# A change to a kernel

A Trainium2 kernel in Tile. Each change is traced through the code before it is run; then its result is given, and at the end why.

## The inputs

From the reference program:

~~~python
kernel_name = 'mk_xattn_seq_d1_seqx_r2_da25b8'
~~~

The reference program's inputs, by name, type and shape:

~~~text
x: float32 [4, 2048, 512]
ctx_1024: float32 [4, 77, 512]
mask_BxSxS2_bk1: bool [4, 2048, 77]
L0_xattn_wq: float32 [512, 512]
L0_xattn_wk: float32 [512, 512]
L0_xattn_wv: float32 [512, 512]
L0_xattn_wo: float32 [512, 512]
L0_xattn_gamma: float32 [512]
L0_xattn_beta: float32 [512]
~~~

## The kernel

This version passes the check below.

~~~python
import contextlib
from contextlib import ExitStack
import concourse.bass as bass
import concourse.tile as tile
from concourse import mybir
from concourse._compat import with_exitstack
F32 = mybir.dt.float32
F32R = mybir.dt.float32r
BF16 = mybir.dt.bfloat16
U8 = mybir.dt.uint8
AF = mybir.ActivationFunctionType
ALU = mybir.AluOpType
AX = mybir.AxisListType
PSUM = bass.MemoryType.PSUM
P = 128
D = 512
H = 16
HD = 32
NK = 77
TAIL_K = 19
NK2 = NK + TAIL_K
NP = H // 2
PW = 160
GH = 4
NG = H // GH
KW = 4 * NK + D
HEADS = [GH * g + j for j in range(GH) for g in range(NG)]
NC_D = D // P
BLK = 256
GRP = 2 * BLK
PLACES = []
for b in range(4):
    cuts = sorted({0, NK - TAIL_K, NK} | ({48} if b < 3 else set()) | {k for k in range(NK) if (b * NK + k) % P == 0})
    for k0, k1 in zip(cuts, cuts[1:]):
        PLACES += [(b, k0, k1, a) for a in ((None,) if k0 < NK - TAIL_K else (0, 1))]
MASKED = -3.38e38
EPS = 1.0e-5
WARM = 9
SR = 64
NPB = 3
KSCALE = 1.0 / HD**0.5
LAST = 56
ORDER = """
E l0 l2 R1 R0 R3 C2 C0 C1 C3 g5 A0 A1 A3 A2 H2 p i3 g4 i2 S0 I2 j2 S1 T0.1 e0.1 T0.2 H0 T0.0 j3 e0.0 T1.0 T0.3 e0.2
T1.1 Q4 T1.2 e0.3 F0 T1.3 I0 e1.2 r0 n0 S2 q4 e1.0 S3 T2.3 T2.0 Q7 N Y0 x1 Q5 i5 F1 e1.1 F3 R2 e1.3 j5 i4 t0 T2.2 r1
F2 n1 e2.2 g6 T3.3 T3.0 T3.2 T2.1 j4 t1 P0.3s P0.2s P0.0s P0.5s e3.3 Q6 q6 G0 q7 B0 B2 e2.0 G3 G1 D0 e2.1 q5 e3.2 T3.1
P0.9s e2.3 r2 e3.1 e3.0 i6 G2 g7 P0.10s P0.11s S4 T4.3 e4.3 P0.7s T4.2 P0.8s i7 e4.2 B1 r3 Z1.s T4.0 e4.0 n2 T4.1 t2
Z0.s Q10 P0.4s n3 t3 P0.6s D2 P0.1s Z3.s S6 T6.2 T6.0 j6 D1 T6.3 P1.3s q10 T6.1 e4.1 r4 P1.0s P1.5s Q9 q9 e6.0 S5 T5.2
T5.0 e6.1 P1.2s P1.1s P1.8s j7 Q14 Z16.s P1.6s n4 t4 S7 Z2.s T7.3 e5.2 e6.3 e6.2 e7.3 T7.0 e7.0 T7.2 T5.3 T5.1 r6
P1.11s T7.1 e7.1 e7.2 q14 P1.10s P1.9s P1.7s P1.4s Q8 q8 Q11 q11 r7 Q13 n6 t6 e5.3 e5.1 e5.0 S9 T9.0 n7 T9.3 t7 r5 n5
V1 a1.1 a1.0 b1.0 x0 g8 i8 j8 g9 b1.1 T9.1 V0 a0.1 T9.2 Z8.s b0.1 x3 Z15.s O2 L1 i9 x2 S8 P3.6s P3.2s P3.8s j9 t5 e9.1
a0.0 b0.0 e9.2 e9.0 +2 T8.3 e8.3 T8.1 e8.1 =24.8 T8.0 e8.0 s2 T8.2 O3 +3 s3 q13 v1 P3.10s Z14.s P3.0s O0 P3.7s P3.9s
P3.1s Z4.s P3.5s e9.3 S10 T10.2 +0 Y1 Z13.s P3.4s x4 T10.3 e8.2 P3.11s P2.7s P2.8s P3.3s T10.1 e10.3 r9 k3 e10.1 T10.0
e10.0 e10.2 r8 n8 f3 P2.5s P2.6s n9 )3 Z5.s P2.4s O1 +1 Q15 q15 s1 t8 Q12 q12 S11 T11.2 T11.1 e11.2 T11.3 e11.3 k2 V3
S12 a3.0 a3.1 s0 v0 k0 P2.1s P2.9s f2 r10 n10 t9 P2.10s P2.3s P2.11s P2.0s P2.2s g11 b3.0 T12.2 Z9.s w3 e11.1 e12.2
i11 j11 b3.1 Z11.s x7 f0 P4.0s P4.1s P4.9s P4.5s P4.8s g10 x5 P4.3s Q18 T12.1 q18 T12.0 T12.3 e12.3 T11.0 e11.0 P4.6s
x6 P4.4s O7 +7 S13 t10 s7 r11 n11 T13.2 T13.3 V2 a2.0 T13.0 P4.11s T13.1 P4.10s P4.7s P4.2s a2.1 b2.1 t11 P5.5s )2 k1
f1 Q19 O6 P5.3s P5.2s P5.10s P5.4s e12.0 S14 T14.1 T14.3 e12.1 r12 n12 T14.0 T14.2 b2.0 +6 s6 P5.9s w2 g12 e13.2 P5.0s
i10 j10 q19 P5.6s P5.8s t12 Q17 q17 Q16 )0 e13.0 e13.3 e14.2 e13.1 r13 n13 v3 )1 S15 T15.2 T15.3 e14.3 P5.11s P5.7s
=16.8 V4 a4.0 L2 P5.1s T15.0 q16 g13 w0 T15.1 t13 P6.9s O5 +5 e14.1 e14.0 r14 x8 S16 s5 k6 f6 T16.0 T16.1 T16.3 w1 n14
T16.2 t14 O4 P6.2s P6.0s P6.3s Q21 q21 i12 e15.2 a4.1 k7 f7 j12 )7 +4 b4.0 b4.1 x11 P6.7s P6.10s Q22 q22 e15.0 e15.1
i13 e15.3 e16.3 e16.1 P6.8s r15 n15 e16.2 S17 T17.2 g14 P6.6s V5 a5.0 a5.1 e17.2 T17.1 T17.0 T17.3 x9 P6.5s s4 t15
P7.2s P6.1s P6.4s b5.0 P7.10s S18 T18.3 P6.11s e16.0 r16 O9 +9 T18.2 Q20 T18.0 q20 O8 +8 P7.1s s9 v2 e17.0 k5 s8 P7.6s
)6 j13 n16 t16 T18.1 e17.1 e18.2 e18.3 e17.3 r17 f5 v4 k9 n17 P7.5s w6 g15 P7.7s P7.9s Z6.s P7.0s )5 P7.11s f9 )9 S19
T19.3 T19.0 T19.2 Q23 q23 Q25 q25 V6 T19.1 t17 b5.1 S20 T20.2 T20.3 e18.0 e18.1 r18 P7.4s T20.0 w7 n18 k8 e19.0 i14
O11 a6.1 b6.1 T20.1 a6.0 b6.0 e19.3 x10 P7.8s P7.3s t18 O10 w9 P8.5s P8.2s P8.9s +11 P8.1s w5 e19.1 e19.2 r19 P8.0s
s11 +10 k4 n19 e20.3 s10 v5 e20.1 S21 T21.1 P8.11s x13 x12 f8 )8 P8.6s P8.3s P8.10s V7 a7.1 e20.0 a7.0 t19 Z7.s P8.8s
P9.4s T21.2 P9.2s Q24 q24 b7.0 P9.10s e21.1 i15 P9.9s Z10.s P9.5s e20.2 P8.7s P8.4s w8 T21.0 T21.3 j14 O12 P9.6s S22
T22.0 +12 T22.3 k10 k11 r20 n20 T22.2 T22.1 P9.0s O13 +13 P9.7s P9.11s e22.0 g17 s13 e21.2 e22.1 e21.0 P9.8s Z12.s
e21.3 P9.3s s12 v6 j15 b7.1 e22.2 Q26 x14 q26 t20 Q27 q27 r21 n21 S23 T23.3 T23.0 T23.1 g16 P9.1s e22.3 r22 V8 a8.1
b8.1 k13 e23.0 x15 a8.0 f4 t21 e23.3 e23.1 T23.2 e23.2 S24 T24.2 e24.2 T24.1 )4 b8.0 Q29 i17 n22 T24.3 f10 i16 )10 q29
T24.0 t22 f13 )13 e24.0 O14 +14 r23 e24.1 s14 S25 T25.0 T25.3 e25.3 n23 j16 T25.1 x16 O16 +16 e25.1 O15 +15 t23 s15 v7
O17 S26 T26.3 j17 e24.3 k15 T26.0 T25.2 P10.8s P10.4s r24 n24 V9 P10.7s P10.2s T26.1 k14 P10.0s w10 P10.6s P10.5s w13
P10.9s x17 P10.11s w4 +17 P10.1s P10.10s a9.1 b9.1 P10.3s e26.3 P11.5s s17 a9.0 e25.2 e25.0 T26.2 P11.3s P11.8s P11.7s
P11.1s P11.4s s16 v8 e26.0 k17 b9.0 f15 x19 P11.10s P11.2s Q28 q28 Q31 q31 g18 r25 n25 t24 P11.11s k12 g19 f17 k16 f16
)15 Q30 e26.1 q30 S27 T27.2 T27.3 T27.1 e27.2 V10 T27.0 e27.0 x18 e26.2 a10.1 t25 S28 T28.1 T28.2 f11 )11 r26 n26
P11.6s T28.0 P11.0s )17 P11.9s T28.3 w15 O19 +19 a10.0 b10.0 t26 P12.8s P12.0s P12.9s P12.3s w11 Q33 e27.3 P12.2s
P12.5s e28.1 e27.1 r27 f14 n27 b10.1 i19 i18 P12.7s O18 +18 s18 S29 T29.0 s19 v9 e28.2 w17 V11 a11.1 a11.0 T29.3 e28.3
b11.0 x23 P12.10s e28.0 k18 j18 t27 P12.4s x20 T29.2 e29.2 P12.1s O20 +20 O21 P13.8s P12.11s P13.5s P13.1s P12.6s
T29.1 P13.3s e29.1 e29.3 )14 w14 P13.2s s20 S30 j19 )16 T30.1 b11.1 T30.0 r28 n28 T30.3 e29.0 r29 e30.1 e30.0 k19
T30.2 e30.2 Q35 q35 Q32 q32 t28 S31 T31.1 T31.3 e31.3 T31.0 P13.0s q33 P13.9s x21 +21 w16 f18 n29 t29 T31.2 Q34 g20
P13.7s f19 )19 f12 e30.3 =40.8 q34 s21 O23 +23 )12 i20 j20 e31.2 =32.8 V12 a12.1 b12.1 a12.0 S32 T32.0 e32.0 T32.3 g21
P13.4s Q37 v10 k21 r30 n30 P13.11s P13.6s q37 T32.2 T32.1 P13.10s b12.0 x24 w19 O22 x22 +22 e31.0 s22 P14.1s e31.1 r31
s23 t30 S33 P14.2s T33.3 T33.0 P14.5s x25 P14.6s e32.3 k20 V13 w12 P14.0s a13.0 a13.1 e32.1 )18 g22 P14.11s P14.3s
e33.0 i21 x26 P14.7s f21 P14.9s n31 t31 f20 )20 P14.8s O25 T33.2 +25 O24 P14.4s P14.10s e33.2 e32.2 T33.1 e33.1 +24
P15.10s S34 T34.0 T34.2 e34.2 )21 s25 r32 T34.3 s24 Q39 q39 b13.1 e34.3 e33.3 P15.6s P15.7s j21 n32 v12 k24 w20 v11
k25 k23 T34.1 e34.1 e34.0 Q36 t32 r33 q36 b13.0 Q38 q38 w21 P15.2s P15.1s P15.8s P15.5s P15.4s P15.11s P15.0s S35
T35.2 T35.1 T35.0 P15.9s x27 P15.3s k22 V14 a14.1 a14.0 g23 n33 t33 P16.4s P16.7s f24 S36 T36.2 T36.1 P16.10s P16.8s
T36.3 r34 b14.1 f25 T36.0 e35.2 e35.0 e36.1 T35.3 )24 w24 P16.2s )25 n34 t34 O27 +27 P16.11s P16.6s w18 Q40 q40 O26
+26 S37 T37.2 T37.1 x29 T37.0 b14.0 P16.0s P16.9s f22 )22 e35.1 i22 e35.3 f23 )23 i23 r35 n35 j22 s27 V15 s26 v13 t35
T37.3 w22 P16.1s e36.0 x28 e37.1 e36.3 e36.2 P16.3s Q43 q43 e37.2 e37.0 a15.1 e37.3 r36 O29 k26 S38 T38.2 T38.0 T38.3
T38.1 e38.1 e38.0 P16.5s P17.1s P17.2s P17.6s O28 +29 +28 s28 s29 P17.7s g24 n36 r37 t36 j23 b15.1 a15.0 b15.0 v14
P17.0s f26 Q41 q41 n37 e38.2 P17.10s P17.8s P17.4s k27 w23 x31 k28 Q42 q42 S39 T39.2 P17.5s w25 T39.1 T39.3 e38.3 f27
k29 i24 P17.11s V16 a16.0 t37 j24 e39.3 r38 b16.0 n38 x30 P17.3s P17.9s S40 T40.3 T40.1 T39.0 e40.3 e39.1 P18.10s
P18.11s P18.8s P18.3s x32 P18.2s )26 P18.1s P18.6s P18.9s x33 O30 +30 s30 T40.0 O31 +31 t38 Q47 T40.2 a16.1 e39.0
e39.2 r39 n39 f28 s31 v15 b16.1 e40.2 e40.0 f29 )29 )28 S41 T41.3 e40.1 e41.3 T41.2 t39 V17 g25 T41.0 a17.1 T41.1
e41.2 L3 P18.4s P18.7s Q45 r40 w26 P18.5s b17.1 P18.0s P19.6s g27 n40 w28 P19.8s q47 Q44 q44 k31 f31 k30 f30 a17.0 i25
j25 S42 T42.1 P19.0s P19.1s P19.7s O33 e41.1 e41.0 )27 T42.0 T42.2 T42.3 e42.3 b17.0 O32 r41 +33 e42.0 s33 t40 S43 +32
e42.2 P19.9s P19.10s T43.2 P19.3s x34 w29 T43.0 P19.11s P19.2s T43.3 g26 x35 P19.5s P19.4s e42.1 T43.1 r42 n41 n42 s32
v16 t41 e43.3 V18 a18.0 a18.1 Q46 Q50 )31 =48.8 e43.1 e43.0 q46 q45 P20.5s i27 j27 P20.3s S44 P20.1s P20.9s x38 w27
q50 b18.0 P20.10s P20.7s T44.1 T44.0 x37 w31 T44.2 t42 O34 k33 T44.3 f33 e43.2 i26 k32 e44.0 e44.1 S45 T45.0 r43
P20.2s P20.6s T45.1 e45.1 P20.4s e44.2 T45.3 e45.3 +34 s34 Q48 O35 b18.1 q48 +35 s35 T45.2 e44.3 j26 r44 n43 t43 )30
f32 v17 n44 e45.2 )33 k35 P20.11s w30 Q51 V19 e45.0 P20.0s k34 a19.1 S46 T46.3 T46.2 T46.0 e46.0 P20.8s P21.9s e46.2
e46.3 )32 T46.1 e46.1 Q49 b19.1 f34 )34 r45 t44 f35 )35 S47 T47.1 T47.0 e47.1 =56.8 P21.0s n45 q49 O36 x36 g29 i29
a19.0 +36 q51 T47.2 T47.3 r46 n46 j29 O37 +37 s37 b19.0 P21.7s P21.3s P21.6s t45 s36 P21.4s e47.3 e47.2 e47.0 S48
T48.2 T48.1 w34 x39 P21.11s g28 P21.1s r47 P21.8s V20 a20.0 b20.0 P21.2s e48.2 v18 w33 k37 P21.5s n47 P21.10s x40
P22.5s P22.1s f37 )37 k36 e48.1 w32 P22.0s P22.3s O39 +39 T48.3 s39 O38 T48.0 +38 s38 v19 t47 P22.6s P22.10s Q54 q54
P22.4s f36 )36 a20.1 e48.0 i28 j28 t46 k39 f39 )39 S49 V21 x41 P22.9s w37 P22.2s P22.11s e48.3 P23.5a a21.1 b20.1
P23.2s k38 f38 T49.0 r48 n48 w36 P23.11a T49.1 e49.1 e49.0 P22.8s Q53 T49.3 e49.3 b21.1 q53 T49.2 e49.2 a21.0 g30
P22.7s O40 P23.6s +40 S50 x43 T50.2 T50.0 e50.0 P23.3s T50.3 e50.3 s40 b21.0 O41 +41 s41 v20 )38 g31 P23.9s x42 T50.1
e50.1 r49 P23.10s n49 e50.2 k40 f40 )40 k41 P23.1s P23.4s t48 x45 Q52 q52 P23.8s P23.7s Q55 q55 S51 T51.3 e51.3 T51.1
T51.2 r50 n50 V22 a22.0 a22.1 P23.0a i31 j31 t49 e51.1 P24.10a S52 T52.0 T52.2 e51.2 e52.2 T52.1 T52.3 b22.0 f41 )41
O43 +43 T51.0 w40 w38 P24.2s P24.9a P24.1a P24.0s P24.11s t50 b22.1 e51.0 e52.3 e52.0 P24.6s O42 r51 n51 P24.7s s43
+42 w39 P24.4s S53 T53.0 s42 v21 T53.3 e53.0 P24.3a x44 i30 V23 a23.0 j30 P24.5s t51 P25.6s P25.4s w35 P24.8s T53.2
T53.1 e52.1 e53.1 r52 n52 b23.0 k43 f43 e53.3 k42 x47 P25.2s P25.8s Q59 O45 +45 s45 q59 x49 S54 T54.0 P25.0s T54.2
P25.9s P25.5s e53.2 e54.0 e54.2 T54.3 )43 P25.3g w43 P25.1s O44 +44 s44 x46 a23.1 v22 Q58 t52 f42 S55 T55.3 r53 n53
k44 k45 T55.1 e54.3 T54.1 e54.1 T55.2 e55.2 P25.10a q58 T55.0 P25.7a Q56 Q57 V24 a24.0 e55.1 t53 q57 q56 S56 b23.1 O47
)42 f44 )44 T56.0 T56.2 x58 w42 a24.1 b24.1 w44 r54 T56.1 T56.3 +47 b24.0 s47 P26.5s P25.11s P26.3s P26.4g e55.3 e56.0
f45 )45 P26.8g P26.6g P26.1s O46 e55.0 r55 +46 s46 n54 t54 O49 +49 x59 P26.0s x61 P26.7g S57 T57.1 T57.0 e56.1 T57.2
x48 e56.3 w45 e56.2 r56 v23 k46 P26.11s P26.10g T57.3 V25 P26.9a P26.2a w41 x57 x63 x53 e57.0 n55 t55 P27.5s S58
P27.6s T58.2 a25.0 e57.3 e57.2 e57.1 n56 P27.9s P27.8g T58.0 a25.1 e58.0 f46 P27.1g )46 Q60 k47 P27.0s w46 x50 x60 q60
b25.0 P27.11g r57 n57 T58.3 T58.1 e58.1 e58.2 t56 e58.3 Q62 S59 T59.3 s49 T59.1 T59.2 q62 P27.10g x62 e59.3 P27.4a O48
+48 r58 s48 b25.1 f47 P27.3g T59.0 P27.2g t57 P27.7a Q61 q61 )47 w47 e59.2 Q63 q63 v24 k48 k49 V26 a26.0 b26.0 n58
P28.4g x52 P28.0s S60 T60.3 T60.1 P28.10g x51 x55 P28.5s P28.1s T60.2 f49 P28.6g P28.3g P28.2g e59.0 e59.1 r59 n59 f48
P28.7g a26.1 b26.1 P28.11a T60.0 t58 O50 +50 V27 e60.1 e60.2 e60.3 P28.8s S61 T61.3 T61.0 T61.2 )49 e60.0 t59 O51 +51
T61.1 P28.9a a27.1 r60 s51 e61.3 b27.1 e61.2 s50 O52 P29.8s P29.5s S62 T62.1 T62.0 P29.9s e61.0 T62.3 P29.10s P29.11a
e61.1 r61 P29.2s a27.0 P29.6s P29.4g P29.3g P29.7g +52 b27.0 O53 +53 P29.0g n60 t60 P29.1g x56 e62.0 x54 v25 k51 T62.2
e62.3 k50 w49 e62.1 V28 a28.1 a28.0 n61 t61 P30.8s f51 )48 w48 P30.5g P30.3g f50 S63 T63.1 T63.2 T63.3 T63.0 b28.1
e62.2 e63.1 P30.2a r62 n62 )51 P30.6s P30.0s P30.4s P30.1s b28.0 P30.9s P30.11s P30.10s O55 O54 V29 +54 s53 +55 s52
v26 t62 P30.7s U62.11s U62.5g e63.0 e63.3 a29.1 b29.1 U62.0s U62.6s e63.2 a29.0 h63.1 h63.0 m63.0 m63.1 U62.7s k52
b29.0 O57 &57 ~57 U62.3s U62.9s U62.2s O56 s55 s54 U62.10a t63 U63.1s U63.2s y57 U63.4s O59 &59 V30 a30.0 a30.1 f52
v27 ~59 U63.8g &56 s56 y56 U62.8a U63.0s U63.7g U62.4a U63.3g U63.6g b30.0 b30.1 U62.1s U63.10g U63.9a k54 U63.5s
U63.11s O58 &58 s58 y58 u56 u59 y59 )52 w52 u58 O61 &61 z59 u57 z57 z58 w57 O60 k55 f55 k53 w59 &60 z56 ~61 y61 W62
c62 d62 f54 u61 z61 )55 W63 X63 w51 w56 w58 )54 w54 ~60 y60 u60 )50 c63 d63 f53 z60 w60 w55 w61 w50 O62 &62 s62 u62
y62 O63 s63 )53 w53 z62 w62 u63 y63 z63 w63
"""
ALONE = {int(w[1:]) for w in ORDER.split() if w[0] in "u@"}
SLOTS = {
    "mm": (
        "5012367450123456702315467023614372546310642574032165070153462705627345064723517024635120462314507614"
        "2304312567025341025430167234501453701274301560147325614530716354027146325410637250463421573064213075"
        "1320764137601264710267045312604123576201746217450632471427635142367052065732410637247652043102653706"
        "2534705632015436205461720302176203651724631250467315462753406127034207364512063742103747063217453162"
        "7405361276524134527106345610273260715627341073426501375064"
    ),
    "q": "1010101010101010",
    "xth": "10101010101010101",
    "xtl": "10101010101010101",
    "xtf": "010101010101010110101010101010",
    "PT": "10100101010101010101010101010101011",
    "B": "0101011010101010101010101010101010",
    "AH": "1001010101010101010101010101010101",
    "AL": "1001010101010101010101010101010101",
    "o": "765401234567215640520163527645132045173620154730264705316407215",
    "nm": "0120120121021021021021021021021021021021021021021021021021021021",
    "sum": "0120120121021021021021021021021021021021021021021021021021021021",
    "ri": "0120120120102102102102102102102102102102102102102102102102102102",
    "st": "012012012012012012012012012012012012012012012012012012012012",
    "mv": "0120120120120102102102102102",
    "rn": "0120121020120120120120120120",
    "mb": "0101",
    "m8": "0000",
}
@with_exitstack
def xattn_layernorm(
    ctx: ExitStack,
    tc: tile.TileContext,
    x: bass.AP,
    xT: bass.AP,
    xT0: bass.AP,
    kin: bass.AP,
    mask: bass.AP,
    wq: bass.AP,
    wv: bass.AP,
    wo: bass.AP,
    gamma: bass.AP,
    beta: bass.AP,
    out: bass.AP,
):
    nc = tc.nc
    NB = mask.shape[0]
    TPB = mask.shape[2]
    NT = NB * TPB
    NBLK = NT // 2
    ctx.enter_context(tc.manual_schedule())
    const = ctx.enter_context(tc.tile_pool(name="const", bufs=1))
    sb = ctx.enter_context(tc.tile_pool(name="sb", bufs=1))
    tiny = ctx.enter_context(tc.tile_pool(name="tiny", bufs=1))
    ps = ctx.enter_context(tc.tile_pool(name="ps", bufs=1, space=PSUM))
    slots = {tag: iter(places) for tag, places in SLOTS.items()}
    def buf(shape, dtype, tag, name):
        pool = tiny if shape[-1] <= H else sb
        return pool.tile(shape, dtype, tag=tag + next(slots[tag]), name=name)
    def once(held, key, shape, dtype, tag):
        if key not in held:
            held[key] = buf(shape, dtype, tag, f"{tag}_{key}")
        return held[key]
    def bank(name):
        return ps.tile([P, 512], F32, tag="mm" + next(slots["mm"]), name=name)
    const.tile([P, 96], F32, name="pad")
    wqh = const.tile([P, NC_D, D], F32R, name="wqh")
    wql = const.tile([P, NC_D, D], F32R, name="wql")
    woh = const.tile([P, NC_D, D], F32R, name="woh")
    wol = const.tile([P, NC_D, D], F32R, name="wol")
    kct = const.tile([P, NG, NB, NK2], F32, name="kct")
    vsb = const.tile([NK2, NB, 2, D // 2], F32, name="vsb")
    gam = const.tile([P, D], F32, name="gam")
    bet = const.tile([P, D], F32, name="bet")
    small = const.tile([P, 128], F32, name="small")
    ident = const.tile([P, D // 2], F32, name="ident")
    ident = ident[:, :P]
    mhalf, mneg, gates, eps = small[:, 0:2], small[:, 2:4], small[:, 4:5], small[:, 6:8]
    pbuf = [const.tile([P, NP, PW], F32, name=f"pbuf{i}") for i in range(NPB)]
    stage_a = buf([P, 2 * NC_D * D], F32, "PT", name="stage_a")
    stage_b = buf([P, 2, NC_D, D], F32, "PT", name="stage_b")
    wq_f = buf([P, NC_D, D], F32, "B", name="wq_f")
    kin_f = stage_a[:, : NC_D * KW].rearrange("p (c w) -> p c w", c=NC_D)
    ctx_h = buf([P, NC_D, NB * NK2], F32R, "B", name="ctx_h")
    wvh = [buf([P, D], F32R, "o", name=f"wvh{c}") for c in range(NC_D)]
    wv2 = [buf([P, 2, D], F32R, t, name=f"wvl{t}") for t in ("AH", "AL")]
    wvl = [wv2[c // 2][:, c % 2] for c in range(NC_D)]
    ctx_2 = [buf([P, 2, NB * NK2], F32R, t, name=f"ctx_l{t}") for t in ("AH", "AL")]
    ctx_s = [[ctx_h[:, c, : NB * NK], ctx_2[c // 2][:, c % 2, : NB * NK]] for c in range(NC_D)]
    def wview(w, c):
        return w[c * P : (c + 1) * P, :]
    def split(hi, lo, src):
        nc.scalar.copy(hi, src)
        nc.vector.tensor_tensor(lo, src, hi.bitcast(F32), ALU.subtract)
    def keys_of(h):
        return slice(TAIL_K, NK2) if h % 2 == 0 else slice(0, NK)
    fx, xh, xl, qd, qp, pts, m8s, mbs = {}, {}, {}, {}, {}, {}, {}, {}
    scs, nmax, sums, bts, ahs, als, pas = {}, {}, {}, {}, {}, {}, {}
    od, pos, mvs, rns, vd, ris, parts = {}, {}, {}, {}, {}, {}, {}
    ends, tmps = {}, {}
    pe_words = [w for w in ORDER.split() if w[0] in "HBQSVWXO"]
    def load_xT(g, c):
        fx[g, c] = buf([P, 2, GRP], F32, "xtf", name=f"xtf_{g}_{c}")
        nc.sync.dma_start(fx[g, c], xT[g, :, c : c + 2])
    def cast_xT(g, c):
        nc.scalar.copy(once(xh, g, [P, NC_D, GRP], F32R, "xth")[:, c : c + 2], fx[g, c])
    def split_xT(g, c):
        l = once(xl, g, [P, NC_D, GRP], F32R, "xtl")
        return nc.gpsimd.tensor_tensor(l[:, c : c + 2], fx.pop((g, c)), xh[g][:, c : c + 2].bitcast(F32), ALU.subtract)
    def q_rows(pq, m, g, rs):
        n = 0
        for c in range(NC_D):
            for w, r in ((wqh, xh), (wqh, xl), (wql, xh)):
                nc.tensor.matmul(pq, w[:, c, m * P : (m + 1) * P], r[g][:, c, rs], start=(n == 0), stop=(n == 11))
                n += 1
    def q_visit(g, m):
        pq = qp[g, m] = bank(f"pq_{g}_{m}")
        if g:
            q_rows(pq, m, g, slice(0, GRP))
        else:
            for i in range(2):
                q_rows(pq[:, i * BLK : (i + 1) * BLK], m + i, 0, slice(BLK, GRP))
    def q_evac(g, m):
        pq = qp.pop((g, m))
        if g:
            nc.vector.tensor_copy(once(qd, g, [P, NG, GRP], F32, "q")[:, m, :], pq)
        else:
            nc.vector.tensor_copy(qd[0][:, m : m + 2, BLK:], pq.rearrange("p (m r) -> p m r", m=2))
    def keys_part(pks, c):
        terms = ((woh, 0), (woh, 1), (wol, 0))
        steps = [(n, m) for n in range(3) for m in range(NG)] if c == 0 else [(n, m) for m in range(NG) for n in range(3)]
        for n, m in steps:
            w, i = terms[n]
            nc.tensor.matmul(
                pks[m][:, : NB * NK],
                w[:, c, m * P : (m + 1) * P],
                ctx_s[c][i],
                start=(c == 0 and n == 0),
                stop=(c == NC_D - 1 and n == 2),
            )
    def keys_evac(m, eng):
        pk = pks[m][:, : NB * NK].rearrange("p (b k) -> p b k", b=NB)
        for dst, src in ((kct[:, m, :, TAIL_K:], pk), (kct[:, m, :, :TAIL_K], pk[:, :, NK - TAIL_K :])):
            if eng is nc.scalar:
                eng.activation(dst, src, AF.Copy, scale=KSCALE)
            else:
                eng.tensor_scalar(dst, src, KSCALE, None, ALU.mult)
    def value_zeros():
        for a, z0 in ((0, 64), (1, 32), (1, 64)):
            nc.gpsimd.memset(vsb[z0 : z0 + 32, :, a], 0.0)
    def values(g):
        pv = vd[g] = bank(f"pv_{g}")
        rows = slice(g * P, min(g * P + P, NB * NK))
        n = 0
        for c in range(NC_D):
            for i, v in ((0, wvh), (0, wvl), (1, wvh)):
                nc.tensor.matmul(pv[: rows.stop - rows.start], ctx_s[c][i][:, rows], v[c], start=(n == 0), stop=(n == 11))
                n += 1
    def values_evac(g, eng):
        rows = min(P, NB * NK - g * P)
        vr = vd[g, 1] = buf([P, D], F32, "o", name=f"v_{g}")
        if eng is nc.scalar:
            eng.copy(vr[:rows], vd.pop(g)[:rows])
        else:
            eng.tensor_copy(vr[:rows], vd.pop(g)[:rows])
    def place(n, queue):
        b, k0, k1, cols = PLACES[n]
        g, r0 = divmod(b * NK + k0, P)
        src = vd[g, 1][r0 : r0 + k1 - k0].rearrange("p (a d) -> p a d", a=2)
        a = slice(0, 2) if cols is None else slice(cols, cols + 1)
        z0 = k0 + TAIL_K if cols == 1 else k0
        queue.dma_start(vsb[z0 : z0 + k1 - k0, b, a], src[:, a])
    def load_wv(c):
        nc.sync.dma_start(stage_b[:, 0, c], wview(wv, c))
    def cast_wv(c):
        nc.gpsimd.dma_start(wvh[c], wview(wv, c))
    def gate():
        nc.gpsimd.tensor_copy(gates, wq_f[:, NC_D - 1, D - 1 :])
    def split_wv(c):
        return nc.vector.tensor_tensor(wvl[c], stage_b[:, 0, c], wvh[c].bitcast(F32), ALU.subtract)
    def load_wo(c):
        nc.sync.dma_start(stage_b[:, 1, c], wview(wo, c))
    def cast_wo():
        nc.gpsimd.dma_start(woh, wo.rearrange("(c p) e -> p c e", p=P))
    def load_affine(i):
        nc.sync.dma_start((gam, bet)[i], (gamma, beta)[i].to_broadcast((P, D)))
    def split_wo(c):
        return nc.vector.tensor_tensor(wol[:, c], stage_b[:, 1, c], woh[:, c].bitcast(F32), ALU.subtract)
    def idents():
        nc.gpsimd.memset(ident, 0.0)
        nc.gpsimd.affine_select(ident, ident, [[-1, P]], ALU.not_equal, 1.0, base=0, channel_multiplier=1)
    def load_mask(b):
        m8s[b] = buf([P, TPB, NK2], U8, "m8", f"m8_{b}")
        nc.sync.dma_start(m8s[b], mask[b])
    def mask_bias(t, n, eng=None):
        b, t0 = divmod(t, TPB)
        ts = slice(t0, t0 + n)
        mb = once(mbs, b, [P, TPB, NK2], BF16, "mb")
        if eng is nc.scalar:
            eng.activation(mb[:, ts], m8s[b][:, ts], AF.Copy, scale=MASKED)
        else:
            return (nc.gpsimd if b else nc.vector).tensor_scalar(mb[:, ts], m8s[b][:, ts], MASKED, None, ALU.mult)
    def wait_for(later, earlier, reason):
        info = mybir.DependencyInfo(mybir.DependencyClass.Sync, mybir.DependencyReason.DATA)
        tc.add_manual_dep(later.ins, earlier.ins.name, info, reason=reason)
    def early_waits(mm, t):
        after = pe_words[pe_words.index(f"S{t}") + 1]
        for part in parts[int(after[1:])] if after[0] == "V" else ():
            wait_for(mm, part, "values' product waits ahead of the scores")
    def scores(t):
        qs, first = qd[t // 4], True
        rs = slice((t % 4) * P, (t % 4) * P + P)
        sc = scs[t] = [bank(f"sc_{t}_{j}") for j in range(GH)]
        for g in range(NG):
            for r0 in range(0, P, SR):
                for j in range(GH):
                    q = slice(HD * j, HD * (j + 1))
                    mm = nc.tensor.matmul(
                        sc[j][r0 : r0 + SR, g * NK : (g + 1) * NK],
                        qs[q, g, rs.start + r0 : rs.start + r0 + SR],
                        kct[q, g, t // TPB, keys_of(j)],
                        start=True,
                        stop=True,
                    )
                    if first:
                        early_waits(mm, t)
                    first = False
    def maxima(t, lo, hi):
        pb = pbuf[t % NPB]
        mb = mbs[t // TPB]
        nm = once(nmax, t, [P, H], F32, "nm")
        for h in HEADS[lo:hi]:
            g, j = divmod(h, GH)
            nc.vector.tensor_tensor_reduce(
                pb[:, h // 2, (h % 2) * NK : (h % 2 + 1) * NK],
                scs[t][j][:, g * NK : (g + 1) * NK],
                mb[:, t % TPB, keys_of(h)],
                -1.0,
                3.0e38,
                ALU.add,
                ALU.min,
                accum_out=nm[:, h : h + 1],
            )
    def exps(t, lo, hi):
        pb = pbuf[t % NPB]
        sm = once(sums, t, [P, H], F32, "sum")
        for h in HEADS[lo:hi]:
            nc.scalar.activation(
                pb[:, h // 2, (h % 2) * NK : (h % 2 + 1) * NK],
                pb[:, h // 2, (h % 2) * NK : (h % 2 + 1) * NK],
                AF.Exp,
                bias=nmax[t][:, h : h + 1],
                scale=-1.0,
                accum_out=sm[:, h : h + 1],
            )
    def recip(t):
        nc.vector.reciprocal(once(ris, t, [P, H], F32, "ri"), sums[t])
    def normalise(t):
        pv = pbuf[t % NPB][:, :, : 2 * NK].rearrange("p q (a k) -> p q a k", a=2)
        rv = ris[t].rearrange("p (q a) -> p q a", a=2)[:, :, :, None]
        return nc.gpsimd.tensor_tensor(pv, pv, rv.to_broadcast((P, NP, 2, NK)), ALU.mult)
    def half_view(ap, r):
        return ap.rearrange("p (g r a) -> p g r a", r=2, a=2)[:, :, r]
    def recip_half(t, r):
        nc.vector.reciprocal(half_view(once(ris, t, [P, H], F32, "ri"), r), half_view(sums[t], r))
    def normalise_half(t, r):
        pv = pbuf[t % NPB].rearrange("p (g r) w -> p g r w", r=2)[:, :, r, : 2 * NK]
        pv = pv.rearrange("p g (a k) -> p g a k", a=2)
        rv = half_view(ris[t], r)[:, :, :, None]
        nc.gpsimd.tensor_tensor(pv, pv, rv.to_broadcast((P, NG, 2, NK)), ALU.mult)
    def transp(t):
        b, tt = divmod(t, 2)
        bt = once(bts, b, [P, 5, 2 * NP * 32], F32, "B")
        if b < NBLK - 1:
            bt = bt.rearrange("p c (q t r) -> p c q t r", q=NP, t=2)[:, :, :, tt, :]
        else:
            bt = bt.rearrange("p c (t q r) -> p c q t r", q=NP, t=2)[:, :, :, tt, :]
        nc.vector.transpose(
            bt.rearrange("p c q r -> p q c r"),
            pbuf[t % NPB].rearrange("p q (c r) -> p q c r", c=5),
        )
    def regroup_part(b, n, queue, cols=slice(0, 2 * NP * 32)):
        pt = once(pts, b, [P, 4, 2, 2 * NP * 32], F32, "PT")
        c, i = divmod(n, 4)
        bt = bts[b][32 * i : 32 * i + 32, :, cols]
        src = bt[:, 2:3].to_broadcast((32, 2, cols.stop - cols.start)) if c == 2 else bt[:, c : c + 4 : 3]
        parts.setdefault(b, []).append(queue.dma_start(pt[32 * c : 32 * c + 32, i, :, cols], src))
    def regroup_tile(t, n, queue):
        tt = t % 2
        regroup_part(t // 2, n, queue, slice(tt * NP * 32, (tt + 1) * NP * 32))
    def av(b):
        pt = pts[b].rearrange("p i a (q t r) -> p i a q t r", q=NP, t=2)
        for i in range(2):
            pas[b, i] = bank(f"pa_{b}_{i}")
        for g in range(NG):
            for j in range(GH):
                h = g * GH + j
                nc.tensor.matmul(
                    pas[b, g // 2][HD * j : HD * (j + 1), (g % 2) * BLK : (g % 2 + 1) * BLK],
                    vsb[:, 2 * b // TPB, h % 2, HD * (h // 2) : HD * (h // 2 + 1)],
                    pt[:NK2, :, h % 2, h // 2].rearrange("p i t r -> p t i r"),
                    start=True,
                    stop=True,
                )
    def av_tile(t):
        b, tt = divmod(t, 2)
        pt = pts[b].rearrange("p i a (t q r) -> p i a t q r", q=NP, t=2)
        pas[b, tt] = bank(f"pa_{b}_{tt}")
        for g in range(NG):
            for j in range(GH):
                h = g * GH + j
                nc.tensor.matmul(
                    pas[b, tt][HD * j : HD * (j + 1), g * P : (g + 1) * P],
                    vsb[:, t // TPB, h % 2, HD * (h // 2) : HD * (h // 2 + 1)],
                    pt[:NK2, :, h % 2, tt, h // 2],
                    start=True,
                    stop=True,
                )
    def at_part(a, b, i, by_tile):
        if by_tile:
            return a[:, :, i * P : (i + 1) * P], pas[b, i].rearrange("p (m r) -> p m r", m=NG)
        return a[:, 2 * i : 2 * i + 2], pas[b, i].rearrange("p (m r) -> p m r", m=2)
    def av_hi(b, i, by_tile=False):
        nc.scalar.copy(*at_part(once(ahs, b, [P, NG, BLK], F32R, "AH"), b, i, by_tile))
    def av_lo(b, i, by_tile=False):
        l, pv = at_part(once(als, b, [P, NG, BLK], F32R, "AL"), b, i, by_tile)
        nc.vector.tensor_tensor(l, pv, at_part(ahs[b], b, i, by_tile)[0].bitcast(F32), ALU.subtract)
    def load_x(t):
        if t < LAST:
            od[t] = buf([P, D], F32, "o", name=f"o_{t}")
        else:
            od[t] = once(ends, t // 4, [P, 4, D], F32, "xth" if t < LAST + 4 else "xtl")[:, t % 4]
        nc.sync.dma_start(od[t], x[t * P : (t + 1) * P, :])
    def resid(t):
        pos[t] = bank(f"po_{t}")
        nc.tensor.matmul(pos[t], ident, od[t], start=True, stop=False)
    def o_proj(t):
        b, tt = divmod(t, 2)
        rs = slice(tt * P, tt * P + P)
        ah, al = ahs[b], als[b]
        first = t not in pos
        if first:
            pos[t] = bank(f"po_{t}")
        for c in range(NC_D):
            for n, (a, w) in enumerate(((ah, woh), (ah, wol), (al, woh))):
                nc.tensor.matmul(
                    pos[t],
                    a[:, c, rs],
                    w[:, c, :],
                    start=(first and c == 0 and n == 0),
                    stop=(c == NC_D - 1 and n == 2),
                )
    def residual(t):
        nc.vector.tensor_tensor(od[t], pos.pop(t), od[t], ALU.add)
    def residual_psum(t):
        nc.vector.tensor_tensor(pos[t], pos[t], od[t], ALU.add)
    def hold(t):
        nc.scalar.copy(once(tmps, t // 2, [P, 2, D], F32, "xtf")[:, t % 2], pos.pop(t))
    def residual_late(t):
        nc.gpsimd.tensor_tensor(od[t], tmps[t // 2][:, t % 2], od[t], ALU.add)
    def moments(t):
        b, tt = divmod(t, 2)
        st = buf([P, 6], F32, "st", name=f"st_{t}")
        nc.vector.bn_stats(st, od[t])
        nc.vector.bn_aggr(once(mvs, b, [P, 2, 2], F32, "mv")[:, tt, :], st)
    def rsqrt(b):
        rn = rns[b] = buf([P, 2, 2], F32, "rn", name=f"rn_{b}")
        mv = mvs[b]
        nc.gpsimd.tensor_tensor(rn[:, 0, :], mv[:, :, 1], eps, ALU.add)
        nc.gpsimd.tensor_tensor(rn[:, 0, :], rn[:, 0, :], mhalf, ALU.pow)
        nc.gpsimd.tensor_tensor(rn[:, 1, :], mv[:, :, 0], rn[:, 0, :], ALU.mult)
        nc.gpsimd.tensor_tensor(rn[:, 1, :], rn[:, 1, :], mneg, ALU.mult)
    def scale(t):
        o = od[t]
        tt = t % 2
        rn = rns[t // 2]
        nc.scalar.activation(o, o, AF.Identity, bias=rn[:, 1, tt : tt + 1], scale=rn[:, 0, tt : tt + 1])
    def gain(t):
        return nc.gpsimd.tensor_tensor(od[t], od[t], gam, ALU.mult)
    def shift(t):
        return nc.gpsimd.tensor_tensor(od[t], od[t], bet, ALU.add)
    def store(t):
        nc.sync.dma_start(out[t * P : (t + 1) * P, :], od.pop(t))
    def moments_one(t):
        st = buf([P, 6], F32, "st", name=f"st_{t}")
        nc.vector.bn_stats(st, pos.get(t, od[t]))
        mvs[t, 1] = tiny.tile([P, 4], F32, tag="mvt", bufs=len(ALONE), name=f"mvt_{t}")
        nc.vector.bn_aggr(mvs[t, 1][:, :2], st)
    def moments_act(t):
        mv = mvs[t, 1] = tiny.tile([P, 4], F32, tag="mvt", bufs=len(ALONE), name=f"mvt_{t}")
        nc.scalar.activation(od[t], pos[t], AF.Identity, scale=1.0 / D, accum_out=mv[:, 0:1])
        nc.scalar.activation(mv[:, 3:4], mv[:, 0:1], AF.Identity, scale=-(D**-0.5))
        nc.scalar.activation(od[t], pos[t], AF.Square, bias=mv[:, 3:4], scale=D**-0.5, accum_out=mv[:, 1:2])
    def rsqrt_one(t):
        mv = mvs[t, 1]
        nc.gpsimd.tensor_tensor(mv[:, 2:3], mv[:, 1:2], eps[:, :1], ALU.add)
        nc.gpsimd.tensor_tensor(mv[:, 2:3], mv[:, 2:3], mhalf[:, :1], ALU.pow)
    def recip_one(t):
        nc.vector.reciprocal(mvs[t, 1][:, 2:3], mvs[t, 1][:, 2:3])
    def shift_one(t):
        mv = mvs[t, 1]
        nc.gpsimd.tensor_scalar(mv[:, 3:4], mv[:, 0:1], mv[:, 2:3], -1.0, ALU.mult, ALU.mult)
    def scale_one(t):
        mv = mvs[t, 1]
        nc.scalar.activation(od[t], pos.pop(t, od[t]), AF.Identity, bias=mv[:, 3:4], scale=mv[:, 2:3])
    def centre(t):
        v = pos.get(t, od[t])
        nc.vector.scalar_tensor_tensor(v, v, mvs[t, 1][:, 0:1], gam, ALU.subtract, ALU.mult)
    def finish(t):
        nc.vector.scalar_tensor_tensor(od[t], pos.pop(t, od[t]), mvs[t, 1][:, 2:3], bet, ALU.mult, ALU.add)
    nc.gpsimd.memset(mhalf, -0.5)
    nc.gpsimd.memset(mneg, -1.0)
    nc.gpsimd.memset(eps, EPS)
    for pb in pbuf:
        nc.gpsimd.memset(pb[:, :, 2 * NK :], 0.0)
    pw = bank("pw")
    one = nc.const_aps.tensor(1.0, (P, 512), BF16)
    for i in range(WARM):
        nc.tensor.matmul(pw, one[:, :P], one, start=True, stop=True)
    for c in range(0, NC_D, 2):
        fx[0, c] = buf([P, 2, GRP], F32, "xtf", name=f"xtf_0_{c}")
    xh[0] = buf([P, NC_D, GRP], F32R, "xth", name="xth_0")
    xl[0] = buf([P, NC_D, GRP], F32R, "xtl", name="xtl_0")
    qd[0] = buf([P, NG, GRP], F32, "q", name="q_0")
    x0h, x0l = xh[0][:, :, :BLK], xl[0][:, :, :BLK]
    f0 = {c: fx[0, c].rearrange("p c r -> p (c r)").rearrange("p (h c r) -> p h c r", h=2, c=2) for c in (0, 2)}
    for c in range(NC_D):
        nc.sync.dma_start(kin_f[:, c], kin[:, c])
    for c in range(0, NC_D, 2):
        nc.sync.dma_start(f0[c][:, 0], xT0[0, :, c : c + 2])
        nc.sync.dma_start(wq_f[:, c], wview(wq, c))
        nc.sync.dma_start(wq_f[:, c + 1], wview(wq, c + 1))
    load_mask(0)
    for c in range(0, NC_D, 2):
        nc.sync.dma_start(f0[c][:, 1], xT0[1, :, c : c + 2])
    value_zeros()
    pks = [bank(f"pk_{m}") for m in range(NG)]
    for c in range(NC_D):
        ctx_f, wk_f = kin_f[:, c, : NB * NK], kin_f[:, c, NB * NK :]
        if c == 0:
            nc.vector.tensor_copy(ctx_s[c][0], ctx_f)
            nc.scalar.copy(woh[:, c], wk_f)
            nc.vector.tensor_tensor(ctx_s[c][1], ctx_f, ctx_s[c][0].bitcast(F32), ALU.subtract)
            nc.vector.tensor_tensor(wol[:, c], wk_f, woh[:, c].bitcast(F32), ALU.subtract)
        else:
            split(ctx_s[c][0], ctx_s[c][1], ctx_f)
            split(woh[:, c], wol[:, c], wk_f)
        keys_part(pks, c)
    pq0 = [bank(f"pq_0_{m}") for m in range(NG)]
    for c in range(NC_D):
        split(x0h[:, c], x0l[:, c], f0[c // 2 * 2][:, 0, c % 2])
        split(wqh[:, c], wql[:, c], wq_f[:, c])
        for m in range(NG):
            for n, (w, r) in enumerate(((wqh, x0h), (wqh, x0l), (wql, x0h))):
                nc.tensor.matmul(
                    pq0[m][:, :BLK],
                    w[:, c, m * P : (m + 1) * P],
                    r[:, c, :],
                    start=(c == 0 and n == 0),
                    stop=(c == NC_D - 1 and n == 2),
                )
    for m in range(0, NG, 2):
        keys_evac(m, nc.scalar)
        keys_evac(m + 1, nc.vector)
    for c in range(0, NC_D, 2):
        split(xh[0][:, c : c + 2, BLK:], xl[0][:, c : c + 2, BLK:], f0[c][:, 1])
    mask_bias(0, TPB)
    for m in range(0, NG, 2):
        nc.scalar.copy(qd[0][:, m, :BLK], pq0[m][:, :BLK])
        nc.vector.tensor_copy(qd[0][:, m + 1, :BLK], pq0[m + 1][:, :BLK])
    for c in range(0, NC_D, 2):
        fx[1, c] = stage_a[:, c * GRP : (c + 2) * GRP].rearrange("p (c r) -> p c r", c=2)
    q4, by = H // 4, {"s": nc.sync, "a": nc.scalar, "g": nc.gpsimd}
    ops = {
        "H": lambda k, part: q_visit(0, k), "I": lambda k, part: q_evac(0, k),
        "E": lambda k, part: gate(), "A": lambda k, part: load_wv(k), "C": lambda k, part: cast_wv(k),
        "F": lambda k, part: split_wv(k), "B": lambda k, part: values(k), "D": lambda k, part: values_evac(k, nc.vector),
        "o": lambda k, part: values_evac(k, nc.scalar),
        "R": lambda k, part: load_wo(k), "p": lambda k, part: cast_wo(), "G": lambda k, part: split_wo(k),
        "Y": lambda k, part: load_affine(k), "N": lambda k, part: idents(),
        "L": lambda k, part: load_mask(k), "M": mask_bias, "=": lambda k, part: mask_bias(k, part, nc.scalar),
        "l": lambda k, part: nc.sync.dma_start(fx[1, k], xT[1, :, k : k + 2]),
        "g": lambda k, part: load_xT(k // 2, k % 2 * 2),
        "i": lambda k, part: cast_xT(k // 2, k % 2 * 2), "j": lambda k, part: split_xT(k // 2, k % 2 * 2),
        "Q": lambda k, part: q_visit(*divmod(k, 4)), "q": lambda k, part: q_evac(*divmod(k, 4)),
        "S": lambda k, part: scores(k), "T": lambda k, part: maxima(k, q4 * part, q4 * part + q4),
        "e": lambda k, part: exps(k, q4 * part, q4 * part + q4), "r": lambda k, part: recip(k),
        "n": lambda k, part: normalise(k), "h": recip_half, "m": normalise_half, "t": lambda k, part: transp(k),
        "V": lambda k, part: av(k), "W": lambda k, part: av_tile(k), "a": av_hi, "b": av_lo,
        "c": lambda k, part: av_hi(k // 2, k % 2, True), "d": lambda k, part: av_lo(k // 2, k % 2, True),
        "x": lambda k, part: load_x(k), "X": lambda k, part: resid(k), "O": lambda k, part: o_proj(k),
        "+": lambda k, part: residual(k), "&": lambda k, part: residual_psum(k),
        "~": lambda k, part: moments_act(k), "s": lambda k, part: (moments_one if k in ALONE else moments)(k),
        "v": lambda k, part: rsqrt(k), "k": lambda k, part: scale(k), "f": lambda k, part: gain(k), ")": lambda k, part: shift(k),
        "u": lambda k, part: rsqrt_one(k), "y": lambda k, part: centre(k), "z": lambda k, part: finish(k),
        "w": lambda k, part: store(k), "*": lambda k, part: hold(k), "#": lambda k, part: residual_late(k),
        "$": lambda k, part: recip_one(k),
        "@": lambda k, part: (rsqrt_one(k), recip_one(k), shift_one(k)), "%": lambda k, part: scale_one(k),
    }
    shared = None
    for word in ORDER.split():
        op, (k, part) = word[0], (word[1:] + ".").split(".")[:2]
        if op in "PU":
            (regroup_part if op == "P" else regroup_tile)(int(k), int(part[:-1]), by[part[-1]])
        elif op == "Z":
            place(int(k), by[part])
        else:
            ins = ops[op](int(k or 0), int(part or 0))
            if op in "FG":
                shared = ins
            elif shared and op in "jnf)":
                wait_for(ins, shared, "VectorE's pass over two tiles of SBUF is begun ahead of GpSimd's")
                shared = None
def kernel(
    x,
    ctx_1024,
    mask_BxSxS2_bk1,
    L0_xattn_wq,
    L0_xattn_wk,
    L0_xattn_wv,
    L0_xattn_wo,
    L0_xattn_gamma,
    L0_xattn_beta,
):
    import numpy as np
    import concourse.bacc as bacc
    from concourse.bass_utils import run_bass_kernel_spmd
    x = np.asarray(x)
    c = np.asarray(ctx_1024)
    mk = np.asarray(mask_BxSxS2_bk1)
    B, S, Dm = x.shape
    NKc = c.shape[1]
    N = B * S
    xf = np.ascontiguousarray(x.reshape(N, Dm))
    arrays = {
        "x": xf,
        "xT": np.ascontiguousarray(xf.reshape(N // GRP, GRP, Dm // P, P).transpose(0, 3, 2, 1)),
        "xT0": np.ascontiguousarray(xf[:GRP].reshape(2, BLK, Dm // P, P).transpose(0, 3, 2, 1)),
        "kin": np.ascontiguousarray(
            np.concatenate(
                [
                    c.reshape(B * NK, Dm // P, P).transpose(2, 1, 0),
                    np.asarray(L0_xattn_wk).reshape(Dm // P, P, Dm).transpose(1, 0, 2),
                ],
                2,
            )
        ),
        "mask": np.ascontiguousarray(
            np.concatenate([mk[..., NK - TAIL_K :], mk], 2).reshape(B, S // P, P, NK2).transpose(0, 2, 1, 3)
        ),
        "wq": np.ascontiguousarray(L0_xattn_wq),
        "wv": np.ascontiguousarray(np.asarray(L0_xattn_wv).reshape(Dm, NP, 2, HD).transpose(0, 2, 1, 3).reshape(Dm, Dm)),
        "wo": np.ascontiguousarray(L0_xattn_wo),
        "gamma": np.ascontiguousarray(L0_xattn_gamma).reshape(1, Dm),
        "beta": np.ascontiguousarray(L0_xattn_beta).reshape(1, Dm),
    }
    nc = bacc.Bacc("TRN2", target_bir_lowering=False, num_devices=1, dynamic_dma_scratch_size=8192)
    args = [
        nc.dram_tensor(n, a.shape, mybir.dt.from_np(a.dtype), kind="ExternalInput").ap() for n, a in arrays.items()
    ]
    o = nc.dram_tensor("out", (N, Dm), F32, kind="ExternalOutput").ap()
    with tile.TileContext(nc, schedule_with_timeline_sim=True) as tc:
        xattn_layernorm(tc, *args, o)
    r = run_bass_kernel_spmd(nc, [arrays], core_ids=[0])
    return r.results[0]["out"].reshape(B, S, Dm)
~~~

## The check

Each version is built for the chip and then run in the instruction-level simulator with its race detector on. The run must end, and the outputs must be finite and agree with the reference within bounds. A version can fail by a data race, a semaphore race, a deadlock, NaN or inf, wrong values, a read of memory that it has not written, or a refusal by the build. The simulator fills memory that was never written with NaN and refuses most reads of bytes that still belong to an earlier tile. Tile gives a tile its slot at its first write; tiles of one tag take their slots in the order in which the code first writes them, while other ready work may be reordered; a deadlock over slots is found when the kernel is built.

## Change 1, to the kernel above

~~~diff
--- before.py
+++ after.py
@@ -40,6 +40,7 @@
 NPB = 3
 KSCALE = 1.0 / HD**0.5
 LAST = 56
+FUSED = range(4, 24)
 ORDER = """
 E l0 l2 R1 R0 R3 C2 C0 C1 C3 g5 A0 A1 A3 A2 H2 p i3 g4 i2 S0 I2 j2 S1 T0.1 e0.1 T0.2 H0 T0.0 j3 e0.0 T1.0 T0.3 e0.2
 T1.1 Q4 T1.2 e0.3 F0 T1.3 I0 e1.2 r0 n0 S2 q4 e1.0 S3 T2.3 T2.0 Q7 N Y0 x1 Q5 i5 F1 e1.1 F3 R2 e1.3 j5 i4 t0 T2.2 r1
@@ -209,7 +210,7 @@
     small = const.tile([P, 128], F32, name="small")
     ident = const.tile([P, D // 2], F32, name="ident")
     ident = ident[:, :P]
-    mhalf, mneg, gates, eps = small[:, 0:2], small[:, 2:4], small[:, 4:5], small[:, 6:8]
+    mhalf, gates = small[:, 0:2], small[:, 4:5]
     pbuf = [const.tile([P, NP, PW], F32, name=f"pbuf{i}") for i in range(NPB)]
     stage_a = buf([P, 2 * NC_D * D], F32, "PT", name="stage_a")
     stage_b = buf([P, 2, NC_D, D], F32, "PT", name="stage_b")
@@ -500,18 +501,27 @@
     def rsqrt(b):
         rn = rns[b] = buf([P, 2, 2], F32, "rn", name=f"rn_{b}")
         mv = mvs[b]
-        nc.gpsimd.tensor_tensor(rn[:, 0, :], mv[:, :, 1], eps, ALU.add)
-        nc.gpsimd.tensor_tensor(rn[:, 0, :], rn[:, 0, :], mhalf, ALU.pow)
-        nc.gpsimd.tensor_tensor(rn[:, 1, :], mv[:, :, 0], rn[:, 0, :], ALU.mult)
-        nc.gpsimd.tensor_tensor(rn[:, 1, :], rn[:, 1, :], mneg, ALU.mult)
+        nc.gpsimd.scalar_tensor_tensor(rn[:, 0, :], mv[:, :, 1], EPS, mhalf, ALU.add, ALU.pow)
+        if b not in FUSED:
+            nc.gpsimd.scalar_tensor_tensor(rn[:, 1, :], mv[:, :, 0], -1.0, rn[:, 0, :], ALU.mult, ALU.mult)
+    def fused(t):
+        return t // 2 in FUSED
     def scale(t):
+        if fused(t):
+            return
         o = od[t]
         tt = t % 2
         rn = rns[t // 2]
         nc.scalar.activation(o, o, AF.Identity, bias=rn[:, 1, tt : tt + 1], scale=rn[:, 0, tt : tt + 1])
     def gain(t):
+        if fused(t):
+            mean = mvs[t // 2][:, t % 2, 0:1]
+            return nc.gpsimd.scalar_tensor_tensor(od[t], od[t], mean, gam, ALU.subtract, ALU.mult)
         return nc.gpsimd.tensor_tensor(od[t], od[t], gam, ALU.mult)
     def shift(t):
+        if fused(t):
+            rstd = rns[t // 2][:, 0, t % 2 : t % 2 + 1]
+            return nc.gpsimd.scalar_tensor_tensor(od[t], od[t], rstd, bet, ALU.mult, ALU.add)
         return nc.gpsimd.tensor_tensor(od[t], od[t], bet, ALU.add)
     def store(t):
         nc.sync.dma_start(out[t * P : (t + 1) * P, :], od.pop(t))
@@ -527,8 +537,7 @@
         nc.scalar.activation(od[t], pos[t], AF.Square, bias=mv[:, 3:4], scale=D**-0.5, accum_out=mv[:, 1:2])
     def rsqrt_one(t):
         mv = mvs[t, 1]
-        nc.gpsimd.tensor_tensor(mv[:, 2:3], mv[:, 1:2], eps[:, :1], ALU.add)
-        nc.gpsimd.tensor_tensor(mv[:, 2:3], mv[:, 2:3], mhalf[:, :1], ALU.pow)
+        nc.gpsimd.scalar_tensor_tensor(mv[:, 2:3], mv[:, 1:2], EPS, mhalf[:, :1], ALU.add, ALU.pow)
     def recip_one(t):
         nc.vector.reciprocal(mvs[t, 1][:, 2:3], mvs[t, 1][:, 2:3])
     def shift_one(t):
@@ -543,8 +552,6 @@
     def finish(t):
         nc.vector.scalar_tensor_tensor(od[t], pos.pop(t, od[t]), mvs[t, 1][:, 2:3], bet, ALU.mult, ALU.add)
     nc.gpsimd.memset(mhalf, -0.5)
-    nc.gpsimd.memset(mneg, -1.0)
-    nc.gpsimd.memset(eps, EPS)
     for pb in pbuf:
         nc.gpsimd.memset(pb[:, :, 2 * NK :], 0.0)
     pw = bank("pw")
~~~

### Trace

1. The hunks, in order.
 - `FUSED = range(4, 24)`: blocks 4 to 23, tiles 8 to 47.
 - `mhalf, gates = ...`: the names `mneg` and `eps` go; `small` keeps its shape.
 - `rsqrt`: one or two GpSimd `scalar_tensor_tensor` instead of four `tensor_tensor`; touches `rn` and `mv`. Row `rn[:, 1]` is written only for unfused blocks.
 - `scale`: returns at once for fused tiles.
 - `gain`: for fused tiles also reads `mvs[t // 2]`, tag `mv`.
 - `shift`: for fused tiles also reads `rns[t // 2]`, tag `rn`.
 - `rsqrt_one`: one instruction with `EPS` and `mhalf[:, :1]`.
 - Two memsets removed.

2. Removed names. Does any printed line still read `mneg` or `eps`? Their readers were `rsqrt` and `rsqrt_one`, both rewritten. `mhalf` is still written by `nc.gpsimd.memset(mhalf, -0.5)` before any `v` or `u` word. `gates` keeps column 4. Closed.

3. Algebra. The old result is x*rstd - mean*rstd, then times gamma plus beta. The fused form is (x - mean)*gamma, then *rstd + beta: the same value. In `rsqrt`, (var + EPS) ** -0.5 equals the old pair, and for unfused blocks (mean * -1.0) * rstd equals the old pair. Shapes: `mv[:, :, 1]`, `mhalf` and `rn[:, 0, :]` are all [P, 2]; `mean` and `rstd` are [P, 1] scalars. No wrong value here.

4. Operand legality. All new operands are in SBUF: `od[t]`, `gam`, `bet`, `mvs`, `rns`, `small`. The rule that GpSimd has no PSUM access is therefore kept: a fused `od[t]` is the SBUF tile written by `residual`. The Trainium skill does not say whether GpSimd accepts `scalar_tensor_tensor`, so that remains a smaller, open risk of a build refusal.

5. The `shared` mechanism. `wait_for(ins, shared, ...)` needs an instruction from `j n f )`. Both new branches return one. `k` is in neither list, so its empty return does no harm. Closed.

6. Lifetime of `mv`. Before the change, the last reader of `mvs[b]` was `rsqrt(b)` at the `v` word. Now `gain` reads it at `f`. Does any `f` of a fused block come after another block has taken the same `mv` slot?
 Slots are drawn at the first `s` of each block through `once(mvs, b, ...)`. The first `s` words run s2, s1, s7, s5, s9, s11, s13, s14, s17, so the block order is 1, 0, 3, 2, 4, 5, 6, 7, 8. The string begins `0120120120`, which gives:
 - block 1: slot 0; block 0: slot 1; block 3: slot 2;
 - block 2: slot 0; block 4: slot 1; block 5: slot 2;
 - block 6: slot 0; block 7: slot 1; block 8: slot 2.
 The pool has `bufs=1` and the slot digit is part of the tag, so each slot holds one tile.

7. First fused trip, block 4 (tiles 8, 9), slot 1. Its `f9 )9` and `f8 )8` stand well ahead of `s14`, the first `s` of block 7. No overlap. This trip closes.

8. Next trip, block 5 (tiles 10, 11), slot 2. Its successor is block 8, first written at `s17`, in `P10.3s e26.3 P11.5s s17`. `f10` stands earlier (`f10 i16 )10`). `f11`, however, stands in `T28.1 T28.2 f11 )11 r26 n26`, two lines after `s17`. So `gain(11)` reads block 5's `mv` after block 8's `mv` is to be first written into the same bytes. In the old code the last reader was `v5`, long before, so the overlap is new.

9. What follows? The first write of block 8's `mv` is VectorE's `bn_aggr` in `moments(17)`. It must wait until every accessor of block 5's tile is done, `gain(11)` on GpSimd included. Can `gain(11)` run before it? The kernel enters `tc.manual_schedule()`, and `ORDER` lays down the sequence. Between `s17` and `f11` stand `r25 n25`: `n25` is GpSimd work that reads `ris[25]`, written by VectorE's `r25` after `s17`. The words `s16 v8` also stand between; `v8` reads block 8's `mv`. The Trainium skill gives VectorE and GpSimd strict FIFO queues. Thus VectorE at `s17` waits for GpSimd's `f11`; GpSimd must first pass `v8` and `n25`; both need VectorE past `s17`. That is a cycle.

10. Lifetime of `rn`, the second new late read. The `v` words run v1, v0, v3, v2, v4, v5, v6, v7, v8, and the string begins `0120121020`. As indices: 0, 1, 2, 0, 1, 2, 1, 0, 2, so v5 holds slot 2 and v8 takes slot 2 again. The last reader of block 5's `rn` used to be `k11` (`k10 k11`, ahead of `s13`). It is now `)11`, which stands after `v8`. Both run on GpSimd: `v8`'s first write waits for a release that needs `)11`, which is later in the same queue. This is a cycle within one engine, independent of VectorE.

11. Could reordering of ready work rescue it? `f11` and `)11` have their data early: `od[11]`, `mvs[5]` and `rns[5]` are all ready after `v5`. A free scheduler could lift them ahead of `s17`. The manual schedule exists to fix the order that the code writes, and the slot strings are fitted to that order, so such a lift is unlikely.

12. Another place, to see whether it is a single accident. Block 6 (tiles 12, 13) has `mv` slot 0; the tenth draw, also 0, is block 9's at `s18`. `f12` stands in `f19 )19 f12`, after both `s18` and `s19 v9`. The same overlap again. Some gains are deferred in the printed order.

13. `rsqrt_one`: (`mv[:, 1:2]` + EPS) ** `mhalf[:, :1]`, written to `mv[:, 2:3]`. The tag `mvt` has `bufs=len(ALONE)`, so no reuse occurs. Closed.

14. Weighing. Arithmetic, shapes and names hold. The fault is lifetime: `gain` and `shift` hold `mv` and `rn` past the reuse of their slots, while `SLOTS` and `ORDER` are unchanged. The `s17`/`f11` cycle is reached first and the `v8`/`)11` cycle comes right after; both are fixed by the written order. The build is forecast to find a deadlock over slots. A refusal of the GpSimd instruction is the smaller alternative.

Verdict before the run: it deadlocks (chance of passing: 6 in 100).

### Result

The version was refused by the build.

~~~text
ValueError: I-1451: Engine Pool is invalid for TensorScalarPtr instruction. Must be DVE. A scalar_tensor_tensor runs only on the Vector engine (DVE), and the compiler refuses the program. Use nc.vector.scalar_tensor_tensor
  line 704, in kernel: xattn_layernorm(tc, *args, o)
  line 649, in xattn_layernorm: ins = ops[op](int(k or 0), int(part or 0))
  line 635, in <lambda>: "v": lambda k, part: rsqrt(k), "k": lambda k, part: scale(k), "f": lambda k, part: gain(k), ")": lambda k, part: shift(k),
  line 504, in rsqrt: nc.gpsimd.scalar_tensor_tensor(rn[:, 0, :], mv[:, :, 1], EPS, mhalf, ALU.add, ALU.pow)
~~~

## Trying a fix

The message names line 504, the first instruction of `rsqrt`: GpSimd cannot take `scalar_tensor_tensor`. `v1` is the first `v` word, so the build stops there. Step 4 left this open. `rsqrt_one`, `gain`, `shift` and the second line of `rsqrt` make the same slip. `centre` and `finish` show the form on VectorE; `pow` stays on GpSimd's proven `tensor_tensor`, which needs `eps` again. Moving `gain` and `shift` leaves the lifetimes of steps 8 and 10: `f11` follows `s17` and `)11` follows `v8`, yet block 8 takes block 5's `mv` and `rn` slots. Statistics of fused blocks must outlive those reuses. `small` has 128 columns and uses only 0 to 7; 20 blocks need 20 * 4 + 20 * 2 = 120, exactly columns 8 to 127, without more SBUF.

~~~diff
--- before.py
+++ after.py
@@ -211,5 +211,5 @@
     ident = const.tile([P, D // 2], F32, name="ident")
     ident = ident[:, :P]
-    mhalf, gates = small[:, 0:2], small[:, 4:5]
+    mhalf, gates, eps = small[:, 0:2], small[:, 4:5], small[:, 6:8]
     pbuf = [const.tile([P, NP, PW], F32, name=f"pbuf{i}") for i in range(NPB)]
     stage_a = buf([P, 2 * NC_D * D], F32, "PT", name="stage_a")
@@ -498,11 +498,19 @@
         st = buf([P, 6], F32, "st", name=f"st_{t}")
         nc.vector.bn_stats(st, od[t])
+        if b in FUSED:
+            i = 8 + 4 * (b - FUSED.start)
+            mvs[b] = small[:, i : i + 4].rearrange("p (t s) -> p t s", t=2)
         nc.vector.bn_aggr(once(mvs, b, [P, 2, 2], F32, "mv")[:, tt, :], st)
     def rsqrt(b):
-        rn = rns[b] = buf([P, 2, 2], F32, "rn", name=f"rn_{b}")
+        if b in FUSED:
+            i = 88 + 2 * (b - FUSED.start)
+            rn = rns[b] = small[:, i : i + 2].rearrange("p (o t) -> p o t", o=1)
+        else:
+            rn = rns[b] = buf([P, 2, 2], F32, "rn", name=f"rn_{b}")
         mv = mvs[b]
-        nc.gpsimd.scalar_tensor_tensor(rn[:, 0, :], mv[:, :, 1], EPS, mhalf, ALU.add, ALU.pow)
+        nc.gpsimd.tensor_tensor(rn[:, 0, :], mv[:, :, 1], eps, ALU.add)
+        nc.gpsimd.tensor_tensor(rn[:, 0, :], rn[:, 0, :], mhalf, ALU.pow)
         if b not in FUSED:
-            nc.gpsimd.scalar_tensor_tensor(rn[:, 1, :], mv[:, :, 0], -1.0, rn[:, 0, :], ALU.mult, ALU.mult)
+            nc.vector.scalar_tensor_tensor(rn[:, 1, :], mv[:, :, 0], -1.0, rn[:, 0, :], ALU.mult, ALU.mult)
     def fused(t):
         return t // 2 in FUSED
@@ -517,10 +525,10 @@
         if fused(t):
             mean = mvs[t // 2][:, t % 2, 0:1]
-            return nc.gpsimd.scalar_tensor_tensor(od[t], od[t], mean, gam, ALU.subtract, ALU.mult)
+            return nc.vector.scalar_tensor_tensor(od[t], od[t], mean, gam, ALU.subtract, ALU.mult)
         return nc.gpsimd.tensor_tensor(od[t], od[t], gam, ALU.mult)
     def shift(t):
         if fused(t):
             rstd = rns[t // 2][:, 0, t % 2 : t % 2 + 1]
-            return nc.gpsimd.scalar_tensor_tensor(od[t], od[t], rstd, bet, ALU.mult, ALU.add)
+            return nc.vector.scalar_tensor_tensor(od[t], od[t], rstd, bet, ALU.mult, ALU.add)
         return nc.gpsimd.tensor_tensor(od[t], od[t], bet, ALU.add)
     def store(t):
@@ -538,5 +546,6 @@
     def rsqrt_one(t):
         mv = mvs[t, 1]
-        nc.gpsimd.scalar_tensor_tensor(mv[:, 2:3], mv[:, 1:2], EPS, mhalf[:, :1], ALU.add, ALU.pow)
+        nc.gpsimd.tensor_tensor(mv[:, 2:3], mv[:, 1:2], eps[:, :1], ALU.add)
+        nc.gpsimd.tensor_tensor(mv[:, 2:3], mv[:, 2:3], mhalf[:, :1], ALU.pow)
     def recip_one(t):
         nc.vector.reciprocal(mvs[t, 1][:, 2:3], mvs[t, 1][:, 2:3])
@@ -553,4 +562,5 @@
         nc.vector.scalar_tensor_tensor(od[t], pos.pop(t, od[t]), mvs[t, 1][:, 2:3], bet, ALU.mult, ALU.add)
     nc.gpsimd.memset(mhalf, -0.5)
+    nc.gpsimd.memset(eps, EPS)
     for pb in pbuf:
         nc.gpsimd.memset(pb[:, :, 2 * NK :], 0.0)
~~~

Every `scalar_tensor_tensor` is now on VectorE, and fused statistics have columns of their own, so `f11` and `)11` hold no reused slot. Only blocks 0 to 3 and 24 to 27 draw from `mv` and `rn`: block 26 takes block 24's `rn` after `k48 k49`, block 27 its `mv` after `v24`. No SBUF is added. The new risk is `small` shared by two engines; its dependencies point backward in `ORDER`, so a pass is likely. Chance of passing: 85 in 100.

The patched version passed the check.

The pass bears out that the engine was the fault, and it cures it: no `scalar_tensor_tensor` is left on GpSimd. The columns of `small` were not tested apart, nor the version on a chip. Given up are GpSimd as the engine of the fused `gain` and `shift` and of the second line of `rsqrt`, and the one-instruction `pow`; `scale` stays dropped for `FUSED`. `shift_one`, on `nc.gpsimd` with a pointer scalar, is untested, since `ORDER` holds no `@`.

## Why change 1 failed

The deciding rule is that an instruction form belongs to the engines the compiler accepts it on, and `scalar_tensor_tensor` belongs to VectorE alone. It comes from the build's message. Before the change, `centre` and `finish` issued the form on `nc.vector`, while `gain`, `shift` and both `rsqrt` helpers used the two-tensor form on GpSimd. `FUSED` does not guard the first refused line, so `v1`, an unfused block, was enough.

On a chip. The build refuses this version, so no program exists and nothing reaches a chip.

The trace in hindsight. Step 4 is where it went wrong. It checked that the operands lie in SBUF, and left whether GpSimd accepts the instruction as a "smaller, open risk". The printed code gave a hint: the passing kernel issues `scalar_tensor_tensor` only through `nc.vector`, and `rsqrt` spends four `tensor_tensor` on GpSimd. Step 13 closed `rsqrt_one` without asking about its engine.

Step 14 then ranked the slot deadlock first. Yet the refusal arises when `rsqrt` is first called, at `v1`, long before `s17`, `f11` or `)11` is written.

Steps 8 and 10 hold on a recount: `mv` slot 2 and `rn` slot 2 pass from block 5 to block 8 ahead of `f11` and `)11`. The deadlock itself was not run. The patched version keeps the late reads but gives fused blocks columns of `small` that no other block takes.

To carry over. When a change puts an instruction such as `scalar_tensor_tensor` on another engine, check first whether that engine may run the instruction at all; if the passing code never issues it there, weigh a refusal at its first call before faults that arise later in the build.
